# A change to a kernel

A Trainium2 kernel in raw Bass. Each change is traced through the code before it is run; then its result is given, and at the end why.

## The inputs

From the reference program:

~~~python
kernel_name = 'mk_prb_d1_jaxref_r8_040e68'
_drawn_inputs = setup_inputs
def setup_inputs(seed: int=0):
    np.random.seed(seed)
    _w = jnp.asarray
    def _L0_attn_setup():
        import jax, jax.numpy as jnp
        import numpy as np
        from jax import lax
        B, L, H = (2, 128, 256)
        E, N, TR, K = (512, 16, 128, 4)
        key = jax.random.key(seed)
        ks = jax.random.split(key, 10)
        s = lambda d: 1.0 / np.sqrt(d)
        return {'input_states': jax.random.normal(ks[0], (B, L, H), jnp.float32), 'W_in': jax.random.normal(ks[1], (H, 2 * E), jnp.float32) * s(H), 'conv_kernel': jax.random.normal(ks[2], (E, 1, K), jnp.float32) * s(K), 'conv_bias': jax.random.normal(ks[3], (E,), jnp.float32) * 0.01, 'W_x': jax.random.normal(ks[4], (E, TR + 2 * N), jnp.float32) * s(E), 'W_dt': jax.random.normal(ks[5], (TR, E), jnp.float32) * s(TR), 'b_dt': jax.random.normal(ks[6], (E,), jnp.float32) * 0.01, 'W_out': jax.random.normal(ks[7], (E, H), jnp.float32) * s(E), 'A_log': jax.random.uniform(ks[8], (E, N), jnp.float32, 0.0, 2.0), 'D': jax.random.normal(ks[9], (E,), jnp.float32)}
    _L0_attn_in = _L0_attn_setup()
    def _L0_ffn_setup():
        import jax, jax.numpy as jnp
        import numpy as np
        B, S, H, E, K, I = (2, 128, 256, 32, 8, 96)
        key = jax.random.key(seed)
        ks = jax.random.split(key, 5)
        scaled = lambda k, shp, fan: jax.random.normal(k, shp, jnp.float32) * fan ** (-0.5)
        return {'hidden_states': jax.random.normal(ks[0], (B, S, H), jnp.float32), 'router_w': scaled(ks[1], (E, H), H), 'w_gate': scaled(ks[2], (E, H, I), H), 'w_up': scaled(ks[3], (E, H, I), H), 'w_down': scaled(ks[4], (E, I, H), I)}
    _L0_ffn_in = _L0_ffn_setup()
    _d = {'L0_attn_input_states': _L0_attn_in['input_states'], 'L0_attn_W_in': _L0_attn_in['W_in'], 'L0_attn_conv_kernel': _L0_attn_in['conv_kernel'], 'L0_attn_conv_bias': _L0_attn_in['conv_bias'], 'L0_attn_W_x': _L0_attn_in['W_x'], 'L0_attn_W_dt': _L0_attn_in['W_dt'], 'L0_attn_b_dt': _L0_attn_in['b_dt'], 'L0_attn_W_out': _L0_attn_in['W_out'], 'L0_attn_A_log': _L0_attn_in['A_log'], 'L0_attn_D': _L0_attn_in['D'], 'L0_ffn_router_w': _L0_ffn_in['router_w'], 'L0_ffn_w_gate': _L0_ffn_in['w_gate'], 'L0_ffn_w_up': _L0_ffn_in['w_up'], 'L0_ffn_w_down': _L0_ffn_in['w_down']}
    _x0 = _d['L0_attn_input_states']
    _d['L0_attn_input_states'] = jax.random.normal(jax.random.fold_in(jax.random.key(seed), 1), (16, 256, 256), dtype=_x0.dtype)
    del _x0
    return _d
def setup_inputs(seed=0):
    import zlib
    import numpy as np
    out = dict(_drawn_inputs(seed))
    spreads = {}
    factors = {'L0_attn_conv_bias': 8.0, 'L0_attn_b_dt': 22.201}
    for name, (base, spread) in spreads.items():
        noise = np.random.default_rng([zlib.crc32(name.encode()), seed]).standard_normal(out[name].shape)
        drawn = base * np.exp(spread * noise) if base else spread * noise
        out[name] = jnp.asarray(drawn.astype(out[name].dtype))
    for name, factor in factors.items():
        out[name] = (out[name] * factor).astype(out[name].dtype)
    return out
~~~

## The kernel

This version passes the check below. Parts that the changes do not touch are left out, as marked.

~~~python
from contextlib import ExitStack
import concourse.bass as bass
from concourse import mybir
F32 = mybir.dt.float32
F32R = mybir.dt.float32r
ALU = mybir.AluOpType
ACT = mybir.ActivationFunctionType
AX_X = mybir.AxisListType.X
P = 128
def build(nc, x_d, w_in_d, conv_k_d, conv_b_d, w_x_d, w_dt_d, b_dt_d, w_out_d, a_log_d, d_d,
          router_d, w_gate_d, w_up_d, w_down_d, out_d):
    BLOCKS, T, H = x_d.shape
    E, NS = a_log_d.shape
    TAPS = conv_k_d.shape[2]
    R = w_dt_d.shape[0]
    X, _, U = w_gate_d.shape
    TT, HT, ET = T // P, H // P, E // P
    UT = X * U // P
    PAIRS = UT // 2
# ... lines 20 to 30 stand in the diff
    GATE_STEP = (13, 14)
    BY_SCALAR = [name for name in FRONT if name not in ("xnT", "logits")]
    NF, NA = len(FRONT), len(BY_SCALAR)
# ... lines 34 to 39 stand in the diff
        for t in range(2):
            at = (2 * p + t) * P
            for e in range(at // U, (at + P - 1) // U + 1):
                found.append((t, max(e * U - at, 0), min((e + 1) * U - at, P), e))
        return found
    assert all(len(pieces(p)) == 4 for p in range(PAIRS)) and PAIRS % RING == 0
    with ExitStack() as ctx:
        def sb(name, shape, dtype=F32):
            return ctx.enter_context(nc.sbuf_tensor(name, shape, dtype))
        def pb(name, shape):
            return ctx.enter_context(nc.psum_tensor(name, shape, F32))
        def sem(name):
            return ctx.enter_context(nc.semaphore(name))
        w_gate = [sb(f"w_gate_{x}", [P, HT, UT * P], F32R) for x in ("hi", "lo")]
        w_up = [sb(f"w_up_{x}", [P, HT, UT * P], F32R) for x in ("hi", "lo")]
        w_in = [sb(f"w_in_{x}", [P, HT, 2 * E], F32R) for x in ("hi", "lo")]
        router = [sb(f"router_{x}", [P, HT, X], F32R) for x in ("hi", "lo")]
        w_x = sb("w_x", [P, ET, R + 2 * NS])
        w_dt = sb("w_dt", [P, E])
        w_out = sb("w_out", [P, ET, H])
        ident = sb("ident", [P, P])
        neg_a = sb("neg_a", [P, ET, NS])
        conv_k = sb("conv_k", [P, ET, TAPS])
        conv_b = sb("conv_b", [P, ET])
        b_dt = sb("b_dt", [P, ET])
        d_quarter = sb("d_quarter", [P, ET])
        x_in = sb("x_in", [P, TT, H])
        stats = sb("stats", [P, TT, 6])
        moments = sb("moments", [P, TT, 2])
        var_eps = sb("var_eps", [P, TT])
        minus_half = sb("minus_half", [P, TT])
        eps = sb("eps", [P, TT])
        rstd = sb("rstd", [P, TT])
        xnT = [sb(f"xnT_{x}", [P, 2, HT, T], F32R) for x in ("hi", "lo")]
        lmax = sb("lmax", [P, TT])
        logit = sb("logit", [P, TT, X])
        expl = sb("expl", [P, TT, X])
        top = sb("top", [P, TT, TOPK])
        rest = sb("rest", [P, TT, X])
        topsum = sb("topsum", [P, TT])
        inv = sb("inv", [P, TT])
        rw = logit
        low = sb("low", [P, T])
        rwT = low[0:X, :]
        bcT = sb("bcT", [2 * NS, T])
        c_tok = sb("c_tok", [P, 2, TT, 2 * NS])
        PAD = TAPS - 1
        u2p = sb("u2p", [P, 2, ET, PAD + T])
        hp = u2p
        u2 = u2p[:, :, :, PAD:]
        dt = sb("dt", [P, 2, ET, T])
        conv = dt
        du2 = sb("du2", [P, 2, ET, T])
        tmp = du2
        gate2 = sb("gate2", [P, ET, T])
# ... lines 95 to 109 stand in the diff
        b_dram = nc.dram_tensor("b_dram", [2, NS, T], F32).ap()
        w_small_loaded = sem("w_small_loaded")
        w_front_loaded = sem("w_front_loaded")
        w_late_loaded = sem("w_late_loaded")
        staged = [sem(f"staged{k}") for k in range(len(staging))]
# ... lines 115 to 117 left out
        zeroed = sem("zeroed")
# ... lines 119 to 139 left out
        b_stored = sem("b_stored")
# ... lines 141 to 151 left out
        b_loaded = [sem(f"b_loaded{c}") for c in range(2)]
        rw_loaded = [sem(f"rw_loaded{m}") for m in range(RING)]
        w_down_loaded = [sem(f"w_down_loaded{m}") for m in range(RING)]
        decay_ready = sem("decay_ready")
        b_ready = sem("b_ready")
# ... lines 157 to 170 stand in the diff
        stored = sem("stored")
        def wait_alone(eng, signal, value):
            if not isinstance(value, int):
                eng.wait_ge(started, 1)
            eng.wait_ge(signal, value)
        splits = [(w_in[0][:, k, :], w_in[1][:, k, :], w_in_d[k * P:(k + 1) * P, :]) for k in range(HT)]
        es, us = X // WGROUPS, X // WGROUPS * U
        for g in range(WGROUPS):
            for dst, src in ((w_gate, w_gate_d), (w_up, w_up_d)):
# ... lines 180 to 185 left out
        def staged_part(k):
            return staging[k % len(staging)][:, 0:splits[k][0].shape[1]]
# ... lines 188 to 190 left out
            eng.tensor_tensor(lo, staged_part(k), hi.bitcast(F32), ALU.subtract).then_inc(split[k % 2], 1)
        def wait_split(eng, count):
            for by in split:
                eng.wait_ge(by, count // 2)
        def first_pair(i, p=0):
# ... lines 196 to 201 stand in the diff
            body(0, 0, True, False)
            with eng.Fori(0, (BLOCKS - 2) // 2) as g:
                body(2 * g + 1, 1, False, False)
                body(2 * g + 2, 0, False, False)
            body(BLOCKS - 1, 1, False, True)
        block = ctx.enter_context(nc.Block())
        @block.sync
        def _(sp):
            def tokens(dram, i):
                one = dram[i, :, :] if isinstance(i, int) else dram[bass.ds(i, 1), :, :].rearrange("o t h -> (o t) h")
# ... lines 212 to 214 left out
            def load_rw(q, p):
                for t, lo, hi, e in pieces(p):
                    sp.dma_start(rw_rep[lo:hi, p % RING, t, :], rw_dram[q, e:e + 1, :].broadcast_to([hi - lo, T])).then_inc(rw_loaded[p % RING], 16)
            def load_down(p, tiles=(0, 1)):
                for t in tiles:
                    rows = w_down_d.rearrange("e i h -> (e i) h")[(2 * p + t) * P:(2 * p + t + 1) * P, :]
                    sp.dma_start(w_down[:, p % RING, t, :], rows).then_inc(w_down_loaded[p % RING], 16)
            load_x(0)
            sp.dma_start(router_rows, router_d).then_inc(w_small_loaded, 16)
            sp.dma_start(neg_a[:, :, :], a_log_d.rearrange("(c p) n -> p c n", p=P)).then_inc(w_small_loaded, 16)
# ... lines 225 to 227 left out
            for k, (hi, lo, src) in enumerate(splits):
                m = k % len(staging)
                if k >= len(staging):
                    sp.wait_ge(split[k % 2], (k - len(staging)) // 2 + 1)
# ... lines 232 to 241 left out
            for p in range(RING):
# ... lines 243 to 249 left out
            def residual(i, first):
                if not first:
                    wait_alone(sp, stored, i * 16)
                sp.dma_start(res[:, :, :], tokens(x_d, i)).then_inc(res_loaded, 16)
            def main(i, q, first, last, ahead):
                for p in range(PAIRS):
                    if p + 2 < PAIRS or not last:
                        if not (first and p == 0):
                            sp.wait_ge(pair_ready, i * PAIRS + p)
                        load_rw(q if p + 2 < PAIRS else 1 - q, (p + 2) % PAIRS)
# ... lines 260 to 262 left out
                    if p == 3 and not first:
                        store(i - 1)
                    if p == 5:
                        residual(i, first)
                    if (p + 2 < PAIRS or not last) and not (first and p == 0):
                        sp.wait_ge(pair_used, i * PAIRS + p)
                        load_down((p + 2) % PAIRS, (0,))
                        if p == 9 and not last:
                            sp.wait_ge(rw_stored, (i + 2) * 16)
                        load_down((p + 2) % PAIRS, (1,))
            main(0, 0, True, False, True)
            with sp.Fori(0, (BLOCKS - 2) // 2 - 1) as g:
                main(2 * g + 1, 1, False, False, True)
                main(2 * g + 2, 0, False, False, True)
            main(BLOCKS - 3, 1, False, False, True)
            main(BLOCKS - 2, 0, False, False, False)
            main(BLOCKS - 1, 1, False, True, False)
            store(BLOCKS - 1)
            sp.wait_ge(stored, BLOCKS * 16)
            sp.wait_ge(rw_stored, BLOCKS * 16)
            sp.wait_ge(b_stored, BLOCKS * 16)
        @block.gpsimd
        def _(pool):
            pool.memset(minus_half[:, :], -0.5).then_inc(started, 1)
            pool.memset(eps[:, :], 1e-5).then_inc(started, 1)
            pool.memset(ident[:, :], 0.0).then_inc(zeroed, 1)
            pool.memset(hp[:, :, :, 0:PAD], 0.0).then_inc(zeroed, 1)
            pool.wait_ge(zeroed, 1)
            pool.affine_select(out=ident[:, :], in_=ident[:, :], compare_op=ALU.not_equal, fill=1.0, base=0,
                               pattern=[[-1, P]], channel_multiplier=1).then_inc(ident_ready, 1)
            def norm(i):
                pool.wait_ge(started, 2)
                pool.wait_ge(moments_ready, i + 1)
                pool.tensor_tensor(var_eps[:, :], moments[:, :, 1], eps[:, :], ALU.add).then_inc(var_ready, 1)
                pool.wait_ge(var_ready, i + 1)
                pool.tensor_tensor(rstd[:, :], var_eps[:, :], minus_half[:, :], ALU.pow).then_inc(rstd_ready, 1)
# ... lines 299 to 312 stand in the diff
                pool.wait_ge(rw_loaded[p % RING], (i * (PAIRS // RING) + p // RING + 1) * 4 * 16)
                pool.wait_ge(pair_mul, i * PAIRS + p + 1)
                pool.tensor_tensor(moe[:, p % RING, :, :], moe[:, p % RING, :, :], rw_rep[:, p % RING, :, :], ALU.mult).then_inc(pair_ready, 1)
            def tap_1(i, q):
# ... lines 317 to 323 stand in the diff
                split_lo(pool, k)
                if k == 3:
# ... lines 326 to 343 stand in the diff
                        weigh(i, PAIR_AT.index(s - 1))
                    elif s == 0 and not first:
                        weigh(i - 1, PAIRS - 1)
                    if not last and s == 4:
                        tap_1(i + 1, 1 - q)
                    if not last and s == 14:
                        step_input(i + 1, 1 - q)
            blocks(pool, main)
            weigh(BLOCKS - 1, PAIRS - 1)
            gated(BLOCKS - 1, 1)
        @block.scalar
        def _(act):
            act.wait_ge(w_small_loaded, 6 * 16)
            act.activation(neg_a[:, :, :], neg_a[:, :, :], ACT.Exp).then_inc(a_exp, 1)
            act.wait_ge(router_turned, 1)
            act.activation(router[0][:, :, :], front_ps[:, 0, 0:HT * X].rearrange("p (k e) -> p k e", k=HT), ACT.Copy).then_inc(router_hi, 1)
# ... lines 360 to 378 stand in the diff
                    act.activation(xnT[0][:, q, :, :], front_ps[:, :, :], ACT.Copy).then_inc(xnT_hi, 1)
                elif name in ("hid0", "hid1"):
                    e = 2 * (name == "hid1")
                    if first_pair(i) and name == "hid0":
                        act.wait_ge(zeroed, 2)
                    act.activation(hp[:, q, e:e + 2, PAD:], front_ps[:, :, :], ACT.Copy).then_inc(front_read_a, 1)
                elif name == "weightsT":
                    act.activation(rwT, front_ps[0:X, 0, :], ACT.Copy).then_inc(front_read_a, 1)
                    act.wait_ge(front_read_a, read_a(i, name))
                    act.dma_start(rw_dram[q, :, :], rwT).then_inc(rw_stored, 16)
                elif name == "low":
                    act.wait_ge(rw_stored, (i + 1) * 16)
                    act.activation(low[:, :], front_ps[:, 0, :], ACT.Copy, scale=0.5)
                    if not first_pair(i):
                        act.wait_ge(b_stored, i * 16)
                    act.activation(bcT[:, :], front_ps[0:2 * NS, 1, :], ACT.Copy, scale=0.5).then_inc(front_read_a, 1)
                    act.wait_ge(front_read_a, read_a(i, name))
                    act.dma_start(b_dram[q, :, :], bcT[0:NS, :]).then_inc(b_stored, 16)
                elif name == "C":
                    act.activation(c_tok[:, q, :, :], front_ps[:, 0, 0:TT * 2 * NS].rearrange("p (t n) -> p t n", t=TT),
                                   ACT.Copy, scale=0.25).then_inc(front_read_a, 1)
                elif name in ("dt0", "dt1"):
                    e = 2 * (name == "dt1")
                    for j in range(2):
                        last = act.activation(conv[:, q, e + j, :], front_ps[:, j, :], ACT.Identity, bias=b_dt[:, e + j:e + j + 1])
                    last.then_inc(front_read_a, 1)
# ... lines 405 to 411 stand in the diff
                act.activation(expl[:, :, :], logit[:, :, :], ACT.Exp).then_inc(expl_ready, 1)
            def conv_first(i, q):
                act.wait_ge(front_read_a, read_a(i, "hid1"))
                for e in range(ET):
                    act.activation(tmp[:, q, e, :], hp[:, q, e, 1:1 + T], ACT.Copy, scale=conv_k[:, e, 1:2])
                for e in range(ET):
                    last = act.activation(conv[:, q, e, :], hp[:, q, e, 0:T], ACT.Identity, bias=conv_b[:, e:e + 1], scale=conv_k[:, e, 0:1])
                last.then_inc(z_ready, 1)
            def conv_silu(i, q):
                act.wait_ge(conv_step, i * 3 + 3)
                act.activation(tmp[:, q, :, :], conv[:, q, :, :], ACT.Tanh, scale=0.5).then_inc(conv_tanh, 1)
            def minus_abs_exp(i, q):
                act.wait_ge(front_read_a, read_a(i, "dt1"))
                act.activation(tmp[:, q, :, :], conv[:, q, :, :], ACT.Abs).then_inc(soft_step, 1)
                act.wait_ge(soft_step, 3 * i + 1)
                act.activation(tmp[:, q, :, :], tmp[:, q, :, :], ACT.Exp, scale=-1.0).then_inc(soft_step, 1)
            def softplus(i, q):
                act.wait_ge(soft_step, 3 * i + 2)
# ... lines 430 to 440 stand in the diff
                for name in FRONT:
                    if STEP[name] == s:
                        front(name, i, q)
                if s == 3:
# ... lines 445 to 451 left out
            for s in range(NS):
                front_at(s, 0, 0)
                for k in SPLIT_AT[s]:
                    act.wait_ge(staged[k % len(staging)], (k // len(staging) + 1) * 16)
                    act.activation(splits[k][0], staged_part(k), ACT.Copy).then_inc(split_hi, 1)
# ... lines 457 to 472 stand in the diff
                        front_at(s, i + 1, 1 - q)
                    if s in GATE_STEP:
                        gate(i, GATE_STEP.index(s))
                    c = (s - 1) // BCH
                    if s % BCH == 1 and (c + 2 < CHUNKS or not last):
                        if c + 2 == CHUNKS:
                            wait_alone(act, b_stored, (i + 2) * 16)
# ... lines 480 to 487 stand in the diff
            dve.wait_ge(a_exp, 1)
            dve.tensor_scalar(neg_a[:, :, :], neg_a[:, :, :], -1.0, None, ALU.mult).then_inc(a_ready, 1)
            dve.tensor_scalar(d_quarter[:, :], d_quarter[:, :], 0.25, None, ALU.mult).then_inc(a_ready, 1)
            def norm(i):
                dve.wait_ge(x_loaded, (i + 1) * 16)
                for c in range(TT):
# ... lines 494 to 496 left out
                for c in range(TT):
                    last = dve.bn_aggr(moments[:, c, :], stats[:, c, :])
                last.then_inc(moments_ready, 1)
            def normed(i):
                dve.wait_ge(rstd_ready, i + 1)
                for c in range(TT):
                    last = dve.tensor_scalar(x_in[:, c, :], x_in[:, c, :], moments[:, c, 0:1], rstd[:, c:c + 1],
                                             ALU.subtract, ALU.mult)
# ... lines 505 to 508 left out
            def logits(i):
                ps = front_ps[:, 0, 0:TT * X].rearrange("p (t e) -> p t e", t=TT)
                dve.wait_ge(front_filled, filled(i, "logits"))
                dve.tensor_reduce(lmax[:, :], ps, AX_X, ALU.max).then_inc(lmax_ready, 1)
                dve.wait_ge(lmax_ready, 2 * i + 1)
                dve.tensor_tensor(logit[:, :, :], ps, lmax[:, :, None].broadcast_to([P, TT, X]), ALU.subtract).then_inc(lmax_ready, 1)
            def route(i):
                wait_alone(dve, expl_ready, i + 1)
                for c in range(TT):
# ... lines 518 to 520 left out
                for c in range(TT):
                    dve.match_replace(rest[:, c, :], top[:, c, :], expl[:, c, :], -1.0)
                dve.tensor_reduce(topsum[:, :], top[:, :, :], AX_X, ALU.add).then_inc(rw_step, 1)
                dve.wait_ge(rw_step, 3 * i + 1)
                dve.reciprocal(inv[:, :], topsum[:, :]).then_inc(rw_step, 1)
                dve.scalar_tensor_tensor(out=rest[:, :, :], in0=rest[:, :, :], scalar=0.0, in1=expl[:, :, :],
                                         op0=ALU.is_lt, op1=ALU.mult).then_inc(rw_step, 1)
                dve.wait_ge(rw_step, 3 * i + 3)
                if not (isinstance(i, int) and i == 0):
                    dve.wait_ge(front_filled, filled(i - 1, "weightsT"))
                dve.scalar_tensor_tensor(out=rw[:, :, :], in0=rest[:, :, :], scalar=0.5,
                                         in1=inv[:, :, None].broadcast_to([P, TT, X]), op0=ALU.mult, op1=ALU.mult).then_inc(rw_ready, 1)
            def gate(i, half):
                dve.wait_ge(gate_tanh, 2 * i + half + 1)
                g = gate2[:, 2 * half:2 * half + 2, :]
                dve.scalar_tensor_tensor(out=g, in0=g, scalar=1.0, in1=front_ps[:, :, :], op0=ALU.add, op1=ALU.mult).then_inc(gate_read, 1)
            def taps(i, q, k):
                dve.wait_ge(conv_step, 3 * i + k - 1)
                for e in range(ET):
                    last = dve.scalar_tensor_tensor(out=conv[:, q, e, :], in0=hp[:, q, e, k:k + T], scalar=conv_k[:, e, k:k + 1],
                                                    in1=conv[:, q, e, :], op0=ALU.mult, op1=ALU.add)
                last.then_inc(conv_step, 1)
            def silu(i, q):
                dve.wait_ge(conv_tanh, i + 1)
                dve.scalar_tensor_tensor(out=u2[:, q, :, :], in0=tmp[:, q, :, :], scalar=1.0, in1=conv[:, q, :, :],
                                         op0=ALU.add, op1=ALU.mult).then_inc(u2_ready, 1)
            def steps(i, q):
# ... lines 548 to 580 stand in the diff
                dve.tensor_tensor(res[:, :, :], res[:, :, :], out_ps[:, :, :], ALU.add).then_inc(res_ready, 1)
            def front_at(s, i, q):
                if s == 0:
                    normed(i)
                if s == 1:
                    turned_lo(i, q)
                if s == 5:
                    logits(i)
                if s == 7:
                    route(i)
                if s in TAP_STEP:
                    taps(i, q, 2 + TAP_STEP.index(s))
# ... lines 593 to 598 left out
                front_at(s, 0, 0)
                for k in SPLIT_AT[s][0::2]:
                    split_lo(dve, k)
            def main(i, q, first, last):
# ... lines 603 to 632 stand in the diff
            pe.wait_ge(ident_ready, 1)
            pe.wait_ge(w_small_loaded, 6 * 16)
            for k in range(HT):
                last = pe.transpose(front_ps[:, 0, k * X:(k + 1) * X], router_rows[:, k * P:(k + 1) * P], ident[0:X, 0:X])
            last.then_inc(router_turned, 1)
            def split_product(out, w, x, start=True, stop=True):
                terms = [(k, a, b) for k in range(HT) for a, b in ((0, 0), (0, 1), (1, 0))]
                for at, (k, a, b) in enumerate(terms):
                    last = pe.matmul(out, w(a, k), x(b, k), start=(at == 0), stop=(at == len(terms) - 1))
                return last
            def front(name, i, q):
                if name == "xnT":
                    if first_pair(i):
                        pe.wait_ge(router_ready, 1)
                    elif not (isinstance(i, int) and i == 1):
                        pe.wait_ge(gate_read, 2 * (i - 1))
                    pe.wait_ge(xn_ready, i + 1)
                    for h in range(HT):
                        for c in range(TT):
                            last = pe.transpose(front_ps[:, h, c * P:(c + 1) * P], x_in[:, c, h * P:(h + 1) * P], ident[:, :])
                elif name == "logits":
                    pe.wait_ge(front_read_a, read_a(i, "hid1"))
                    for c in range(TT):
                        last = split_product(front_ps[:, 0, c * X:(c + 1) * X], lambda a, k: xnT[a][:, q, k, c * P:(c + 1) * P],
                                             lambda b, k: router[b][:, k, :])
                elif name in ("hid0", "hid1"):
                    if name == "hid0":
                        pe.wait_ge(front_read_v, i + 1)
                        if first_pair(i):
# ... lines 662 to 664 left out
                    for j in range(2):
                        m = 2 * (name == "hid1") + j
                        last = split_product(front_ps[:, j, :], lambda a, k: w_in[a][:, k, m * P:(m + 1) * P],
                                             lambda b, k: xnT[b][:, q, k, :])
                elif name == "weightsT":
                    pe.wait_ge(rw_ready, i + 1)
                    for c in range(TT):
                        last = pe.transpose(front_ps[0:X, 0, c * P:(c + 1) * P], rw[:, c, :], ident[:, :])
                elif name == "low":
                    pe.wait_ge(front_read_a, read_a(i, "weightsT"))
                    if first_pair(i):
                        pe.wait_ge(w_front_loaded, 2 * 16)
                    pe.wait_ge(u2_ready, i + 1)
                    for e in range(ET):
                        last = pe.matmul(front_ps[:, 0, :], w_x[:, e, 0:R], u2[:, q, e, :], start=(e == 0), stop=(e == ET - 1))
                    for e in range(ET):
                        last = pe.matmul(front_ps[0:2 * NS, 1, :], w_x[:, e, R:R + 2 * NS], u2[:, q, e, :],
                                         start=(e == 0), stop=(e == ET - 1))
                elif name == "C":
                    pe.wait_ge(front_read_a, read_a(i, "dt1"))
                    for c in range(TT):
                        last = pe.matmul(front_ps[:, 0, c * 2 * NS:(c + 1) * 2 * NS], bcT[:, c * P:(c + 1) * P],
                                         ident[0:2 * NS, 0:2 * NS], start=True, stop=True)
                elif name in ("dt0", "dt1"):
# ... lines 689 to 693 left out
            def gate(i, q, half, last):
                if half == 0:
                    if not last:
                        pe.wait_ge(front_read_a, read_a(i + 1, "C"))
                    else:
                        pe.wait_ge(gate_read, 2 * i)
                else:
                    pe.wait_ge(gate_read, 2 * i + 1)
                for j in range(2):
                    m = ET + 2 * half + j
# ... lines 704 to 725 stand in the diff
                    group = (2 * p + 1) * WGROUPS // UT
# ... lines 727 to 738 stand in the diff
                if p == 0 and not first_pair(i):
                    pe.wait_ge(res_ready, i)
                for j in range(2):
                    for c in range(TT):
                        last = pe.matmul(out_ps[:, c, :], moe[:, p % RING, j, c * P:(c + 1) * P], w_down[:, p % RING, j, :],
                                         start=(p == 0 and j == 0 and c == 0), stop=False, skip_group_check=True)
                last.then_inc(pair_used, 1)
# ... lines 746 to 768 stand in the diff
                            pair_in(i, q, p, which)
                        if which == 1 and p >= 2:
# ... lines 771 to 780 stand in the diff
                        if not last and STEP[name] == s:
                            front(name, i + 1, 1 - q)
                    if s in GATE_STEP:
# ... lines 784 to 793 stand in the diff
        'L0_ffn_w_gate', 'L0_ffn_w_up', 'L0_ffn_w_down']
def kernel(**inputs):
    import numpy as _np
    import concourse.bacc as _bacc
# ... lines 798 to 810 left out
~~~

## The check

Each version is built for the chip and then run in the instruction-level simulator with its race detector on. The run must end, and the outputs must be finite and agree with the reference within bounds. A version can fail by a data race, a semaphore race, a deadlock, NaN or inf, wrong values, a read of memory that it has not written, or a refusal by the build. The simulator fills memory that was never written with NaN and refuses most reads of bytes that still belong to an earlier tile. The race detector takes semaphore waits and drains, with what follows from them, as order. Queue order serves between TensorE's matmuls and transposes, except in the row-tile case below; on another engine it does not order a compute instruction's write after an earlier compute instruction's read, whatever the distance. It also counts as data races, when nothing orders them, two engines on one PSUM bank and 32-partition quadrant, reads included; two matmuls from different row tiles of one tiling mode into one bank and quadrant; and two Pool instructions in which different Q7 cores both read or both write the same 16 partitions, the cores being counted from each operand's start partition. A wait on an engine's compute instruction covers its earlier compute instructions. Most reads of SBUF or PSUM bytes last written under another tensor's name are refused, padding included.

## Change 1, to the kernel above

~~~diff
--- before.py
+++ after.py
@@ -20,11 +20,15 @@
     TOPK = 8
     assert (TT, HT, ET, R, NS) == (2, 2, 4, P, 16) and BLOCKS % 2 == 0 and UT == 24
     HALVES = [2, 2, 1, 0, 2, 2, 2, 2, 2, 1, 1, 1, 2, 1, 1, 2]
-    AHEAD = 2
+    AHEAD = 1
     assert HALVES[0] == 2 and len(HALVES) == NS and sum(HALVES) == 2 * PAIRS
     def halves(s):
         return range(sum(HALVES[:s]), sum(HALVES[:s + 1]))
     PAIR_AT = [s for p in range(PAIRS) for s in range(NS) if 2 * p + 1 in halves(s)]
+    def early(s):
+        return halves(s)[:1]
+    def late(s):
+        return halves(s)[1:]
     FRONT = ["xnT", "hid0", "hid1", "logits", "weightsT", "low", "dt0", "dt1", "C"]
     STEP = {"xnT": 1, "hid0": 2, "hid1": 3, "logits": 4, "weightsT": 8, "low": 9, "dt0": 10, "dt1": 11, "C": 12}
     TAP_STEP = (5, 6)
@@ -34,6 +38,8 @@
     BCH = 2
     CHUNKS = NS // BCH
     RING = 3
+    STATES = 4
+    BANKS = 3
     WGROUPS = 4
     def pieces(p):
         found = []
@@ -95,15 +101,15 @@
         b_rep = sb("b_rep", [P, 2, BCH, T])
         rw_rep = sb("rw_rep", [P, RING, 2, T])
         w_down = sb("w_down", [P, RING, 2, H])
-        decay = sb("decay", [P, 2, ET, T])
-        state = sb("state", [P, 2, ET, T])
+        state = sb("state", [P, STATES, ET, T])
         acc = sb("acc", [P, TT, E])
         moe = sb("moe", [P, RING, 2, T])
         res = sb("res", [P, TT, H])
-        staging = [x[:, m, :, :].rearrange("p e t -> p (e t)") for x in (decay, state) for m in range(2)]
+        staging = [state[:, m, :, :].rearrange("p e t -> p (e t)") for m in range(STATES)]
         router_rows = acc[0:X, 0, 0:H]
-        pair_ps = pb("pair_ps", [P, 2, 2, 2, T])
-        turn_ps = pb("turn_ps", [P, TT, E])
+        pair_ps = pb("pair_ps", [P, BANKS, 2, T])
+        decay = pb("decay", [P, 2, 2, T])
+        turn_ps = pb("turn_ps", [P, E])
         out_ps = pb("out_ps", [P, TT, H])
         front_ps = pb("front_ps", [P, 2, T])
         rw_dram = nc.dram_tensor("rw_dram", [2, X, T], F32).ap()
@@ -157,14 +163,17 @@
         scanned = sem("scanned")
         turned = sem("turned")
         added = sem("added")
-        pair_filled = sem("pair_filled")
+        gate_in = sem("gate_in")
+        up_in = sem("up_in")
         pair_tanh = sem("pair_tanh")
         pair_mul = sem("pair_mul")
         pair_ready = sem("pair_ready")
         pair_used = sem("pair_used")
         y_turned = sem("y_turned")
-        y_step = sem("y_step")
+        gate_done = sem("gate_done")
+        y_summed = sem("y_summed")
         y_ready = sem("y_ready")
+        decay_zeroed = sem("decay_zeroed")
         out_filled = sem("out_filled")
         res_loaded = sem("res_loaded")
         res_ready = sem("res_ready")
@@ -196,6 +205,10 @@
             return isinstance(i, int) and i == 0 and p == 0
         def filled(i, name):
             return i * NF + FRONT.index(name) + 1
+        def bank(p, which):
+            return pair_ps[:, (2 * p + which) % BANKS, :, :]
+        def half_at(i, n, h):
+            return (i * NS + n) * 2 + h + 1
         def read_a(i, name):
             return i * NA + BY_SCALAR.index(name) + 1
         def blocks(eng, body):
@@ -299,14 +312,15 @@
             def step_input(i, q):
                 pool.wait_ge(dt_ready, i + 1)
                 pool.tensor_tensor(du2[:, q, :, :], u2[:, q, :, :], dt[:, q, :, :], ALU.mult).then_inc(du_ready, 1)
-            def state_input(i, q, n, m):
+            def state_input(i, q, n):
+                m = n % STATES
                 if n == 0:
                     pool.wait_ge(du_ready, i + 1)
                 if n % BCH == 0:
                     c = n // BCH
                     pool.wait_ge(b_loaded[c % 2], (i * (CHUNKS // 2) + c // 2 + 1) * 16)
-                if not (isinstance(i, int) and i == 0 and n < 2):
-                    pool.wait_ge(turned, i * NS + n - 1)
+                if not (isinstance(i, int) and i == 0 and n < STATES):
+                    pool.wait_ge(turned, half_at(i, n - STATES, 1))
                 pool.tensor_tensor(state[:, m, :, :], du2[:, q, :, :],
                                    b_rep[:, n // BCH % 2, n % BCH, :][:, None, :].broadcast_to([P, ET, T]), ALU.mult).then_inc(b_ready, 1)
             def weigh(i, p):
@@ -317,7 +331,7 @@
                 pool.wait_ge(z_ready, i + 1)
                 pool.tensor_tensor(conv[:, q, :, :], conv[:, q, :, :], tmp[:, q, :, :], ALU.add).then_inc(conv_step, 1)
             def gated(i, q):
-                pool.wait_ge(y_ready, 2 * i + 1)
+                pool.wait_ge(y_summed, 2 * i + 2)
                 pool.tensor_tensor(u2[:, q, :, :], u2[:, q, :, :], gate2[:, :, :], ALU.mult).then_inc(y_ready, 1)
             norm(0)
             for k in range(1, len(splits), 2):
@@ -326,18 +340,18 @@
                     tap_1(0, 0)
             step_input(0, 0)
             wait_split(pool, len(splits))
-            pool.memset(decay[:, :, :, 0:1], 0.0).then_inc(zeroed, 1)
-            state_input(0, 0, 0, 0)
+            state_input(0, 0, 0)
+            state_input(0, 0, 1)
             def main(i, q, first, last):
                 for s in range(NS):
                     if s == 1:
                         weigh(i, 0)
                         if not first:
                             gated(i - 1, 1 - q)
-                    if s < NS - 1:
-                        state_input(i, q, s + 1, (s + 1) % 2)
+                    if s < NS - 2:
+                        state_input(i, q, s + 2)
                     elif not last:
-                        state_input(i + 1, 1 - q, 0, 0)
+                        state_input(i + 1, 1 - q, s + 2 - NS)
                     if not last and s == 0:
                         norm(i + 1)
                     if s > 1 and s - 1 in PAIR_AT:
@@ -360,19 +374,23 @@
             def load_b(q, c):
                 src = b_dram[q, c * BCH:(c + 1) * BCH, :]
                 act.dma_start(b_rep[:, c % 2, :, :], src[None, :, :].broadcast_to([P, BCH, T])).then_inc(b_loaded[c % 2], 16)
-            def decays(i, q, n, m):
-                if n == 0:
+            def decays(i, q, n, h):
+                if n == 0 and h == 0:
                     act.wait_ge(dt_ready, i + 1)
-                if not (isinstance(i, int) and i == 0 and n < 2):
-                    act.wait_ge(scanned, i * NS + n - 1)
-                for e in range(ET):
-                    last = act.activation(decay[:, m, e, 1:T], dt[:, q, e, 1:T], ACT.Exp, scale=neg_a[:, e, n:n + 1])
+                if not (isinstance(i, int) and i == 0 and n == 0):
+                    act.wait_ge(scanned, half_at(i, n - 1, h))
+                for j in range(2):
+                    e = 2 * h + j
+                    last = act.activation(decay[:, h, j, 1:T], dt[:, q, e, 1:T], ACT.Exp, scale=neg_a[:, e, n:n + 1])
                 last.then_inc(decay_ready, 1)
+            def tanh(i, units):
+                for p in (b // 2 for b in units if b % 2 == 0):
+                    pair(i, p)
             def pair(i, p):
-                act.wait_ge(pair_filled, i * PAIRS + p + 1)
+                act.wait_ge(gate_in, i * PAIRS + p + 1)
                 if not (isinstance(i, int) and i == 0 and p < RING):
                     act.wait_ge(pair_used, i * PAIRS + p - RING + 1)
-                act.activation(moe[:, p % RING, :, :], pair_ps[:, p % 2, 0, :, :], ACT.Tanh, scale=0.5).then_inc(pair_tanh, 1)
+                act.activation(moe[:, p % RING, :, :], bank(p, 0), ACT.Tanh, scale=0.5).then_inc(pair_tanh, 1)
             def front(name, i, q):
                 act.wait_ge(front_filled, filled(i, name))
                 if name == "xnT":
@@ -405,7 +423,7 @@
             def gate(i, half):
                 act.wait_ge(gate_filled, 2 * i + half + 1)
                 if half == 0 and not first_pair(i):
-                    act.wait_ge(y_ready, 2 * i)
+                    act.wait_ge(y_ready, i)
                 act.activation(gate2[:, 2 * half:2 * half + 2, :], front_ps[:, :, :], ACT.Tanh, scale=0.5).then_inc(gate_tanh, 1)
             def router_exp(i):
                 act.wait_ge(lmax_ready, i * 2 + 2)
@@ -430,11 +448,10 @@
                 act.activation(tmp[:, q, :, :], tmp[:, q, :, :], ACT.Ln, bias=1.0).then_inc(soft_step, 1)
             def first_state(i, q):
                 if not (isinstance(i, int) and i == 0):
-                    act.wait_ge(y_turned, i)
+                    act.wait_ge(y_turned, 2 * i)
                 for c in range(TT):
-                    act.wait_ge(turned, i * NS + 1)
-                    last = act.activation(acc[:, c, :], turn_ps[:, c, :], ACT.Copy, scale=c_tok[:, q, c, NS:NS + 1])
-                last.then_inc(added, 1)
+                    act.wait_ge(turned, half_at(i, 0, c))
+                    act.activation(acc[:, c, :], turn_ps[:, :], ACT.Copy, scale=c_tok[:, q, c, NS:NS + 1]).then_inc(added, 1)
             def front_at(s, i, q):
                 if s == 12:
                     softplus(i, q)
@@ -457,16 +474,21 @@
             act.wait_ge(b_stored, 16)
             for c in range(2):
                 load_b(0, c)
-            act.wait_ge(zeroed, 3)
-            decays(0, 0, 0, 0)
+            for h in range(2):
+                decays(0, 0, 0, h)
             def main(i, q, first, last):
                 for s in range(NS):
-                    if s < NS - 1:
-                        decays(i, q, s + 1, (s + 1) % 2)
-                    elif not last:
-                        decays(i + 1, 1 - q, 0, 0)
-                    if s in PAIR_AT:
-                        pair(i, PAIR_AT.index(s))
+                    for h in range(2):
+                        if h == 1:
+                            tanh(i, early(s))
+                        elif s > 0:
+                            tanh(i, late(s - 1))
+                        elif not first:
+                            tanh(i - 1, late(NS - 1))
+                        if s < NS - 1:
+                            decays(i, q, s + 1, h)
+                        elif not last:
+                            decays(i + 1, 1 - q, 0, h)
                     if s == 1:
                         first_state(i, q)
                     if not last:
@@ -480,8 +502,10 @@
                         act.wait_ge(b_ready, i * NS + (c + 1) * BCH)
                         load_b(q if c + 2 < CHUNKS else 1 - q, (c + 2) % CHUNKS)
             blocks(act, main)
+            tanh(BLOCKS - 1, late(NS - 1))
         @block.vector
         def _(dve):
+            dve.memset(decay[:, :, :, 0:1], 0.0).then_inc(decay_zeroed, 1)
             dve.wait_ge(router_hi, 1)
             dve.tensor_tensor(router[1][:, :, :], front_ps[:, 0, 0:HT * X].rearrange("p (k e) -> p k e", k=HT),
                               router[0][:, :, :].bitcast(F32), ALU.subtract).then_inc(router_ready, 1)
@@ -548,33 +572,39 @@
                 dve.wait_ge(soft_step, 3 * i + 3)
                 dve.scalar_tensor_tensor(out=dt[:, q, :, :], in0=conv[:, q, :, :], scalar=0.0, in1=tmp[:, q, :, :],
                                          op0=ALU.max, op1=ALU.add).then_inc(dt_ready, 1)
-            def scan(i, n, m):
-                dve.wait_ge(decay_ready, i * NS + n + 1)
-                dve.wait_ge(b_ready, i * NS + n + 1)
-                h = state[:, m, :, :].rearrange("p e t -> p (e t)")
-                dve.tensor_tensor_scan(h, decay[:, m, :, :].rearrange("p e t -> p (e t)"), h, 0.0,
+            def scan(i, n, h):
+                if first_pair(i) and n == 0 and h == 0:
+                    dve.wait_ge(decay_zeroed, 1)
+                dve.wait_ge(decay_ready, half_at(i, n, h))
+                if h == 0:
+                    dve.wait_ge(b_ready, i * NS + n + 1)
+                x = state[:, n % STATES, 2 * h:2 * h + 2, :].rearrange("p e t -> p (e t)")
+                dve.tensor_tensor_scan(x, decay[:, h, :, :].rearrange("p e t -> p (e t)"), x, 0.0,
                                        ALU.mult, ALU.add).then_inc(scanned, 1)
-            def add_state(i, q, n):
-                for c in range(TT):
-                    dve.wait_ge(turned, i * NS + n + 1)
-                    scale = c_tok[:, q, c, NS + n:NS + n + 1]
-                    dve.wait_ge(added, i * NS + n)
-                    last = dve.scalar_tensor_tensor(out=acc[:, c, :], in0=turn_ps[:, c, :], scalar=scale,
-                                                    in1=acc[:, c, :], op0=ALU.mult, op1=ALU.add)
-                last.then_inc(added, 1)
-            def pair(i, p):
-                dve.wait_ge(pair_tanh, i * PAIRS + p + 1)
-                m = moe[:, p % RING, :, :]
-                dve.scalar_tensor_tensor(out=m, in0=m, scalar=1.0, in1=pair_ps[:, p % 2, 0, :, :],
-                                         op0=ALU.add, op1=ALU.mult).then_inc(y_step, 1)
-                dve.wait_ge(y_step, i * PAIRS + p + 1)
-                dve.tensor_tensor(m, m, pair_ps[:, p % 2, 1, :, :], ALU.mult).then_inc(pair_mul, 1)
-            def gated_sum(i, q):
-                dve.wait_ge(y_turned, i + 1)
-                for e in range(ET):
+            def add_state(i, q, n, c):
+                dve.wait_ge(turned, half_at(i, n, c))
+                scale = c_tok[:, q, c, NS + n:NS + n + 1]
+                dve.wait_ge(added, half_at(i, n - 1, c))
+                dve.scalar_tensor_tensor(out=acc[:, c, :], in0=turn_ps[:, :], scalar=scale,
+                                         in1=acc[:, c, :], op0=ALU.mult, op1=ALU.add).then_inc(added, 1)
+            def pair(i, units):
+                for p, which in (divmod(b, 2) for b in units):
+                    m = moe[:, p % RING, :, :]
+                    if which == 0:
+                        dve.wait_ge(pair_tanh, i * PAIRS + p + 1)
+                        dve.scalar_tensor_tensor(out=m, in0=m, scalar=1.0, in1=bank(p, 0),
+                                                 op0=ALU.add, op1=ALU.mult).then_inc(gate_done, 1)
+                    else:
+                        dve.wait_ge(up_in, i * PAIRS + p + 1)
+                        dve.wait_ge(gate_done, i * PAIRS + p + 1)
+                        dve.tensor_tensor(m, m, bank(p, 1), ALU.mult).then_inc(pair_mul, 1)
+            def gated_sum(i, q, h):
+                dve.wait_ge(y_turned, 2 * i + h + 1)
+                for j in range(2):
+                    e = 2 * h + j
                     last = dve.scalar_tensor_tensor(out=u2[:, q, e, :], in0=u2[:, q, e, :], scalar=d_quarter[:, e:e + 1],
-                                                    in1=turn_ps[:, e // 2, (e % 2) * T:(e % 2 + 1) * T], op0=ALU.mult, op1=ALU.add)
-                last.then_inc(y_ready, 1)
+                                                    in1=turn_ps[:, j * T:(j + 1) * T], op0=ALU.mult, op1=ALU.add)
+                last.then_inc(y_summed, 1)
             def total(i):
                 dve.wait_ge(out_filled, i + 1)
                 dve.wait_ge(res_loaded, (i + 1) * 16)
@@ -603,30 +633,33 @@
                 for s in range(NS):
                     if s - 1 in GATE_STEP:
                         gate(i, GATE_STEP.index(s - 1))
-                    if s == 1:
-                        pair(i, 0)
-                        if not first:
-                            gated_sum(i - 1, 1 - q)
-                    scan(i, s, s % 2)
+                    for h in range(2):
+                        scan(i, s, h)
+                        if s > 1:
+                            add_state(i, q, s - 1, h)
+                        elif s == 0 and not first:
+                            add_state(i - 1, 1 - q, NS - 1, h)
+                        elif s == 1 and not first:
+                            gated_sum(i - 1, 1 - q, h)
+                        if h == 1:
+                            pair(i, early(s))
+                        elif s > 0:
+                            pair(i, late(s - 1))
+                        elif not first:
+                            pair(i - 1, late(NS - 1))
                     if s == 0 and not last:
                         norm(i + 1)
-                    if s > 1:
-                        add_state(i, q, s - 1)
-                    elif s == 0 and not first:
-                        add_state(i - 1, 1 - q, NS - 1)
-                    if s > 1 and s - 1 in PAIR_AT:
-                        pair(i, PAIR_AT.index(s - 1))
-                    elif s == 0 and not first:
-                        pair(i - 1, PAIRS - 1)
                     if not last:
                         front_at(s, i + 1, 1 - q)
                     if s == 2 and not first:
                         total(i - 1)
             blocks(dve, main)
             end = BLOCKS - 1
-            pair(end, PAIRS - 1)
-            add_state(end, 1, NS - 1)
-            gated_sum(end, 1)
+            pair(end, late(NS - 1))
+            for c in range(TT):
+                add_state(end, 1, NS - 1, c)
+            for h in range(2):
+                gated_sum(end, 1, h)
             total(end)
         @block.tensor
         def _(pe):
@@ -704,22 +737,25 @@
                     done = split_product(front_ps[:, j, :], lambda a, k: w_in[a][:, k, m * P:(m + 1) * P],
                                          lambda b, k: xnT[b][:, q, k, :])
                 done.then_inc(gate_filled, 1)
-            def turn(i, n, m):
-                pe.wait_ge(scanned, i * NS + n + 1)
-                if n > 0:
-                    pe.wait_ge(added, i * NS + n)
-                elif not (isinstance(i, int) and i == 0):
-                    pe.wait_ge(y_ready, 2 * i - 1)
-                for c in range(TT):
-                    for e in range(ET):
-                        last = pe.transpose(turn_ps[:, c, e * P:(e + 1) * P], state[:, m, e, c * P:(c + 1) * P], ident[:, :])
+            def turn(i, n, c):
+                if c == 0:
+                    pe.wait_ge(scanned, half_at(i, n, 1))
+                if c == 1 or n > 0:
+                    pe.wait_ge(added, half_at(i, n, c) - 1)
+                elif not first_pair(i):
+                    pe.wait_ge(y_summed, 2 * i)
+                for e in range(ET):
+                    last = pe.transpose(turn_ps[:, e * P:(e + 1) * P], state[:, n % STATES, e, c * P:(c + 1) * P], ident[:, :])
                 last.then_inc(turned, 1)
-            def turn_y(i):
-                pe.wait_ge(added, (i + 1) * NS)
-                for e in range(ET):
+            def turn_y(i, h):
+                if h == 0:
+                    pe.wait_ge(added, half_at(i, NS - 1, 1))
+                else:
+                    pe.wait_ge(y_summed, 2 * i + 1)
+                for j in range(2):
                     for c in range(TT):
-                        at = (e % 2) * T + c * P
-                        last = pe.transpose(turn_ps[:, e // 2, at:at + P], acc[:, c, e * P:(e + 1) * P], ident[:, :])
+                        at, e = j * T + c * P, 2 * h + j
+                        last = pe.transpose(turn_ps[:, at:at + P], acc[:, c, e * P:(e + 1) * P], ident[:, :])
                 last.then_inc(y_turned, 1)
             def pair_in(i, q, p, which):
                 if isinstance(i, int) and i == 0:
@@ -727,12 +763,13 @@
                     wait_split(pe, HT + (group + 1) * 2 * HT)
                 if which == 0 and not (isinstance(i, int) and i == 0 and p < 2):
                     pe.wait_ge(pair_mul, i * PAIRS + p - 1)
+                if which == 1 and not first_pair(i, p):
+                    pe.wait_ge(gate_done, i * PAIRS + p)
                 for j in range(2):
                     t = 2 * p + j
-                    last = split_product(pair_ps[:, p % 2, which, j, :], lambda a, k: (w_gate, w_up)[which][a][:, k, t * P:(t + 1) * P],
+                    last = split_product(bank(p, which)[:, j, :], lambda a, k: (w_gate, w_up)[which][a][:, k, t * P:(t + 1) * P],
                                          lambda b, k: xnT[b][:, q, k, :])
-                if which == 1:
-                    last.then_inc(pair_filled, 1)
+                last.then_inc(up_in if which else gate_in, 1)
             def pair_out(i, p):
                 pe.wait_ge(w_down_loaded[p % RING], (i * (PAIRS // RING) + p // RING + 1) * 2 * 16)
                 pe.wait_ge(pair_ready, i * PAIRS + p + 1)
@@ -746,23 +783,32 @@
             def project_y(i, q):
                 if isinstance(i, int) and i == 0:
                     pe.wait_ge(w_late_loaded, 16)
-                pe.wait_ge(y_ready, 2 * i + 2)
+                pe.wait_ge(y_ready, i + 1)
                 for e in range(ET):
                     for c in range(TT):
                         last = pe.matmul(out_ps[:, c, :], u2[:, q, e, c * P:(c + 1) * P], w_out[:, e, :],
                                          start=False, stop=(e == ET - 1), skip_group_check=True)
                 last.then_inc(out_filled, 1)
+            def second(i, s, first):
+                if s == 0 and not first:
+                    turn(i - 1, NS - 1, 1)
+                elif s == 1 and not first:
+                    turn_y(i - 1, 1)
+                elif s > 1:
+                    turn(i, s - 1, 1)
             for name in FRONT:
                 front(name, 0, 0)
-                if name in ("logits", "C"):
+                if name == "C":
                     for which in range(2):
-                        pair_in(0, 0, int(name == "C"), which)
+                        pair_in(0, 0, 0, which)
             def main(i, q, first, last):
                 for s in range(NS):
                     if s == 0 and not first:
-                        turn(i - 1, NS - 1, 1)
-                    if s > 2:
-                        turn(i, s - 1, (s - 1) % 2)
+                        turn(i - 1, NS - 1, 0)
+                    if s == 1 and not first:
+                        turn_y(i - 1, 0)
+                    if s > 1:
+                        turn(i, s - 1, 0)
                     for h in halves(s):
                         p, which = h // 2, h % 2
                         if not (first and p < AHEAD):
@@ -771,10 +817,13 @@
                             pair_out(i, p - 2)
                         elif which == 1 and not first:
                             pair_out(i - 1, PAIRS - 2 + p)
-                        if s == 1 and h == min(halves(1)) and not first:
-                            turn_y(i - 1)
-                    if s in (1, 2):
-                        turn(i, s - 1, (s - 1) % 2)
+                        if h == min(halves(s)):
+                            second(i, s, first)
+                    if not halves(s):
+                        second(i, s, first)
+                    if s == 1:
+                        for c in range(TT):
+                            turn(i, 0, c)
                     if s == 2 and not first:
                         project_y(i - 1, 1 - q)
                     for name in FRONT:
@@ -784,10 +833,12 @@
                         gate(i, q, GATE_STEP.index(s), last)
             blocks(pe, main)
             end = BLOCKS - 1
-            turn(end, NS - 1, 1)
+            for c in range(TT):
+                turn(end, NS - 1, c)
             pair_out(end, PAIRS - 2)
             pair_out(end, PAIRS - 1)
-            turn_y(end)
+            for h in range(2):
+                turn_y(end, h)
             project_y(end, 1)
 _INS = ['L0_attn_input_states', 'L0_attn_W_in', 'L0_attn_conv_kernel', 'L0_attn_conv_bias', 'L0_attn_W_x',
         'L0_attn_W_dt', 'L0_attn_b_dt', 'L0_attn_W_out', 'L0_attn_A_log', 'L0_attn_D', 'L0_ffn_router_w',
~~~

### Trace

1. The diff, hunk by hunk.
   - Constants: `AHEAD` goes from 2 to 1, and `early(s)`/`late(s)`, `STATES = 4` and `BANKS = 3` appear.
   - Buffers: `decay` leaves SBUF for PSUM as [P,2,2,T]; `state` has 4 slots; `staging` is those 4 slots; `pair_ps` is [P,3,2,T]; `turn_ps` is [P,E].
   - Semaphores: `gate_in`, `up_in`, `gate_done`, `y_summed` and `decay_zeroed` are new; `pair_filled` and `y_step` go.
   - Helpers: `bank` and `half_at`.
   - Pool: `state_input` takes slot n % 4 and waits on half turns; `gated` waits on `y_summed`; the decay memset goes; state inputs run two steps ahead.
   - Scalar: `decays` per half, `tanh`, `gate` on `y_ready`, `first_state` per half.
   - Vector: memset of `decay`, then half-wise `scan`, `add_state`, `pair` and `gated_sum`.
   - PE: half-wise `turn` and `turn_y`, unit-wise `pair_in`, `second`, and one pair fewer in the prologue.

2. PSUM space and legality. `pair_ps` takes 3 banks (2·256·4 = 2 KiB each), `decay` 2, `turn_ps` 1, `out_ps` 1 and `front_ps` 1, which is 8 in all. The scan reads `decay` from PSUM and `state` from SBUF. The Trainium skill allows VectorE one PSUM tensor input and fp32 writes into PSUM by ScalarE and VectorE, so the operands are legal. In SBUF, `decay` gives up 2 slots and `state` gains 2, so the sum is unchanged.

3. Is the zero column of `decay` written before ScalarE uses those banks? `dve.memset(decay[:, :, :, 0:1], 0.0)` is DVE's first instruction. ScalarE's first `decays` does `act.wait_ge(dt_ready, i + 1)`, which a later DVE compute instruction increments, and a wait on an engine's compute instruction covers its earlier compute instructions. The first scan adds `dve.wait_ge(decay_zeroed, 1)`. Removing Pool's memset leaves `zeroed` at 2, and the only remaining waits printed ask for 1 and 2.

4. `decay` reuse. `decays(i, q, n, h)` waits `scanned >= half_at(i, n - 1, h)`. At i=0, n=1, h=0 that is 1, the first half scan; at i=1, n=0, h=1 it is 32, the last half scan of block 0. The two halves are separate banks, so the write cannot meet the reader.

5. Pair banks. Unit b = 2p + which uses bank b % 3. For which=0 the former tenant is unit 2p−3, the up half of pair p−2, and `pair_mul >= i*PAIRS + p - 1` covers it. For which=1 it is unit 2p−2, the gate of pair p−1, and `gate_done >= i*PAIRS + p` covers it. The ScalarE reader of a gate comes before that DVE read through `pair_tanh`. A block has 24 units, a multiple of 3, so the numbering carries across blocks.

6. `turn_ps`, now one bank. `turn(i, n, c)` waits `added >= 32i + 2n + c`, exactly the adds before it. `turn_y(i, 0)` waits 32(i+1), `turn_y(i, 1)` waits `y_summed >= 2i + 1`, and the next block's first turn waits `y_summed >= 2(i+1)`. `first_state` writes `acc` only after `y_turned >= 2i`. Each reuse has its reader's count.

7. `state` reuse. `state_input` n waits `turned >= half_at(i, n - 4, 1)`. In step s, n = s+2, so it needs turn s−2, which PE issues by its step s−1. The first four inputs need no turn. `wait_split(pool, len(splits))` comes before them, so the staged weights have been consumed. No circular wait lies in this slot count.

8. Does moving the state inputs one step earlier break the wait on their source? `state_input` with n == 0 does `pool.wait_ge(du_ready, i + 1)`. `du_ready` rises in `step_input`, in `pool.tensor_tensor(du2[...], ...).then_inc(du_ready, 1)`, on the same Pool queue. The prologue calls `step_input(0, 0)` first, so `du_ready` can reach 1 and `state_input(0, 0, 0)` and `(0, 0, 1)` go through.

9. Run Pool's `main(0, 0, True, False)`. Steps 0 to 13 satisfy `if s < NS - 2` and call inputs 2 to 15. At s = 14, `14 < 14` is false, so `elif not last: state_input(i + 1, 1 - q, s + 2 - NS)` becomes `state_input(1, 1, 0)`. There n = 0, and the wait is `du_ready >= 2`.

10. Who brings `du_ready` to 2? Only `step_input(1, 1)`, and its call is the unchanged `if not last and s == 14: step_input(i + 1, 1 - q)`. It stands after the `state_input` call, and after the `weigh` branch, in the body of the same step. Pool's stream therefore meets the wait before the multiplication that would satisfy it. In the old version the n = 0 input of the next block ran at s = 15, after `step_input` at s = 14. The new look-ahead of two moves the input into step 14 without moving its producer.

11. Can another engine raise `du_ready`? The printed increment is in Pool's `step_input` alone, and no ScalarE, VectorE, PE or SP code shown increments it. Pool cannot issue past its own unmet wait, so `du_ready` stays at 1. This is independent of timing: block 0, step 14, every schedule. The other engines then run dry: DVE's scan of block 1 needs `b_ready >= 17`, PE waits on scans, and SP never gets its final stores.

12. Does something else stop the run earlier? PE's prologue fills pair 0 only, and `first and p < AHEAD` skips exactly those two units. Unit 3 waits `gate_done >= 1`, met by `early(0)` in DVE's step 0 after ScalarE's tanh in its step 0. Unit 7 in step 5 needs the gate of pair 2 (unit 4), consumed in step 2. `pair_out(0, 1)` after unit 7 needs Pool's weigh at step 2. None of these waits on a later step, so block 0 proceeds up to Pool's step 14.

13. Weighing. Banks, halves and counters line up, and no race or unwritten read was found ahead of the stop. The certain fault is Pool waiting for `du_ready >= 2` ahead of its own increment in step 14 of block 0. The forecast is a deadlock.

Verdict before the run: it deadlocks (chance of passing: 2 in 100).

### Result

The version deadlocked.

~~~text
DeadlockException: Deadlock detected!
simulate(): machine quiescent with 40 timeline(s) still parked — deadlock:
  core 0 I-1855: parked on SemWait { wait: SyncWait { sync_type: semaphore, id: 155, ant_name: Some("scanned"), wait_mode: sem_ge_reg, wait_value: None, wait_reg: Some("Activation_tmp_1852") }, receive_overhead_ns: 8 }
  core 0 I-200: parked on SemWait { wait: SyncWait { sync_type: semaphore, id: 162, ant_name: Some("pair_ready"), wait_mode: sem_ge_imm, wait_value: Some(11), wait_reg: None }, receive_overhead_ns: 0 }
  core 0 I-3186: parked on SemWait { wait: SyncWait { sync_type: semaphore, id: 154, ant_name: Some("b_ready"), wait_mode: sem_ge_reg, wait_value: None, wait_reg: Some("DVE_tmp_3183") }, receive_overhead_ns: 7 }
  core 0 I-5203: parked on SemWait { wait: SyncWait { sync_type: semaphore, id: 157, ant_name: Some("added"), wait_mode: sem_ge_reg, wait_value: None, wait_reg: Some("PE_tmp_5200") }, receive_overhead_ns: 29 }
[cut]
~~~

## Trying a fix

Steps 9 to 11 found it: Pool parks on `du_ready >= 2` with `b_ready` at 16, so DVE's parked `b_ready` wait needs 17. The `pair_ready` 11 wait needs pair 10, weighed only in Pool's step 15. `step_input` must precede the next block's input 0.

~~~diff
--- before.py
+++ after.py
@@ -361,5 +361,5 @@
                     if not last and s == 4:
                         tap_1(i + 1, 1 - q)
-                    if not last and s == 14:
+                    if not last and s == 13:
                         step_input(i + 1, 1 - q)
             blocks(pool, main)
~~~

At the end of step 13 Pool multiplies `du2` for the next block, then step 14 finds `du_ready` raised. The new risk is waiting earlier for `dt_ready`. Its DVE producer likely needs at most `b_ready` for input 15, already issued in step 13, and `weigh` of pair 9 is done too. `b_rep` chunk 0 loads after input 13. Later blocks, never reached before, could hide a second fault, but their half counts recount cleanly. Chance of passing: 88 in 100.

The patched version passed the check.

The run confirms the order fault and the patch cures it; it was not run on a chip. From the end of step 13 to the `state_input` call of step 14 no other Pool instruction stands, so only input 0 gains a producer ahead of it. The two-step look-ahead stays. The forecast's "never reached before" is false for DVE, ScalarE and PE, parked in loop blocks. Its word on the left-out DVE lines was a guess.

## Why change 1 failed

The rule comes from the code: an engine that waits on a count which only its own later instruction raises never gets there. Before the change, the next block's input 0 was issued at `s = 15`, one step after `step_input` at `s = 14`, which protected `du_ready`. The Trainium skill's PSUM page states that GpSimdE's queue is strict FIFO, so a chip would hang too.

The trace in hindsight. The forecast was right, and steps 8 to 11 decided it. Recounted, `b_ready >= 17`, the eight PSUM banks, `half_at` and the pair-bank counts hold.

Step 11 is false where it says "PE waits on scans": `scanned` is 32, which meets PE's wait, and PE is parked on `added`, waiting for 31 with the count at 30.

Step 12's claim that block 0 proceeds is borne out, since DVE, ScalarE and PE are parked on register-held values, which belong to loop blocks. The patched version passed, so the banks, halves and reuse counts of steps 2 to 7 hold in the simulator. Step 3 counted `zeroed` from printed lines; some are left out.

To carry over. When a change issues work further ahead on one in-order engine, recheck at the block boundary each wait of the moved call, and confirm that the instruction which increments it on that same engine still comes first.
